# A change to a kernel

A Trainium2 kernel in raw Bass. Each change is traced through the code before it is run; then its result is given, and at the end why.

## The inputs

From the reference program:

~~~python
kernel_name = 'mk_conv_attn_hybrid_d2_conv_nchw1024_r4_63558c'
~~~

The reference program's inputs, by name, type and shape:

~~~text
x: float32 [8, 256, 16, 16]
L0_conv_paddings: int32 [2]
L0_conv_a1_wq: float32 [256, 256]
L0_conv_a1_bq: float32 [256]
L0_conv_a1_wk: float32 [256, 256]
L0_conv_a1_bk: float32 [256]
L0_conv_a1_wv: float32 [256, 256]
L0_conv_a1_bv: float32 [256]
L0_conv_a1_wo: float32 [256, 256]
L0_conv_a1_bo: float32 [256]
L0_conv_a1_bias: float32 [225, 8]
L0_conv_a2_wq: float32 [256, 256]
L0_conv_a2_bq: float32 [256]
L0_conv_a2_wk: float32 [256, 256]
L0_conv_a2_bk: float32 [256]
L0_conv_a2_wv: float32 [256, 256]
L0_conv_a2_bv: float32 [256]
L0_conv_a2_wo: float32 [256, 256]
L0_conv_a2_bo: float32 [256]
L0_conv_a2_bias: float32 [225, 8]
L0_conv_n1_w: float32 [256]
L0_conv_n1_b: float32 [256]
L0_conv_n2_w: float32 [256]
L0_conv_n2_b: float32 [256]
L0_conv_n3_w: float32 [256]
L0_conv_n3_b: float32 [256]
L0_conv_c1_w: float32 [256, 512, 1, 1]
L0_conv_c1_b: float32 [256]
L0_conv_c2_w: float32 [256, 256, 3, 3]
L0_conv_c2_b: float32 [256]
L0_conv_bn_g: float32 [256]
L0_conv_bn_b: float32 [256]
L0_conv_fc1_w: float32 [512, 256]
L0_conv_fc1_b: float32 [512]
L0_conv_fc2_w: float32 [256, 512]
L0_conv_fc2_b: float32 [256]
L1_attn_w_qkv: float32 [256, 768]
L1_attn_w_out: float32 [256, 256]
L1_ffn_gate_w: float32 [8, 256]
L1_ffn_expert_w: float32 [8, 256, 256]
~~~

## The kernel

This version passes the check below. Parts that the changes do not touch are left out, as marked.

~~~python
from contextlib import ExitStack
import concourse.bass as bass
import numpy as np
from concourse import mybir
B, C, HW = 8, 256, 16
TOK = HW * HW
P = 128
HALVES = C // P
TILES = TOK // P
WS = 8
WTOK = WS * WS
NH, HD = 8, 32
HID = 512
L1H, L1D = 16, 16
# ... lines 15 to 20 stand in the diff
EPS = 1e-5
BANK = 512
ITERS = B // 2
VEC = {}
for _name, _n in (("bqk", 8), ("nw", 4), ("nb", 4), ("bv", 4), ("bo", 4), ("c1b", 2), ("c2b", 2), ("bng", 2),
                  ("bnb", 2), ("n3w", 2), ("n3b", 2), ("fc1b", 4)):
    VEC[_name] = (sum(n for _, n in VEC.values()), _n)
NVEC = sum(n for _, n in VEC.values())
CST = {}
for _name, _n in (("ident", P), ("dct", P), ("idct", P), ("dcsum", WTOK), ("causal", P), ("later", P), ("head", L1H), ("before", 64),
                  ("cos", TOK), ("sin", 2 * TOK)):
    CST[_name] = (sum(n for _, n in CST.values()), _n)
# ... lines 33 to 38 stand in the diff
CONV_CHUNKS = 6
CONV_CHUNK = W_CONV // CONV_CHUNKS
SECOND_CHUNKS = B - 2
SECOND_CHUNK = sum(W_SECOND.values()) // SECOND_CHUNKS
assert CONV_CHUNKS * CONV_CHUNK == W_CONV and SECOND_CHUNKS * SECOND_CHUNK == sum(W_SECOND.values())
def build(nc, a, out):
    f32, f16, bf16 = mybir.dt.float32, mybir.dt.float16, mybir.dt.bfloat16
    ALU, ACT, AX = mybir.AluOpType, mybir.ActivationFunctionType, mybir.AxisListType.X
    ds = bass.ds
    scratch = nc.dram_tensor("rope_scratch", [2, 2, 4, P, TOK], f16, kind="Internal").ap()
    keep = ExitStack()
    with keep:
        def sb(stack, name, shape, dt=f32):
            return stack.enter_context(nc.sbuf_tensor(name, shape, dt))
        in_use = []
        def sem(name):
            in_use.append(nc.alloc_semaphore(name=name))
            return in_use[-1]
        def sems(name):
            return [sem(f"{name}{p}") for p in range(2)]
# ... lines 59 to 70 left out
        zst = sb(keep, "zst", [P, HALVES, B, 6])
        small = sb(keep, "small", [P, 64])
        hi, lo = {}, {}
        second = [sb(keep, f"second{x}", [P, SECOND_CHUNKS * SECOND_CHUNK], f16) for x in "hl"]
        c0 = 0
# ... lines 76 to 78 left out
        psum = [keep.enter_context(nc.psum_tensor(f"ps{p}", [P, 4 * BANK], f32)) for p in range(2)]
        def col(name, k=0, n=1):
            return vec[:, VEC[name][0] + k:VEC[name][0] + k + n]
# ... lines 82 to 84 left out
        def bank(p, k, n=1):
            return psum[p][:, k * BANK:(k + n) * BANK]
        shared = dict(f32=f32, f16=f16, bf16=bf16, ALU=ALU, ACT=ACT, AX=AX, ds=ds, hi=hi, lo=lo, psum=psum, sb=sb, sem=sem,
                      sems=sems, col=col, const=const, bank=bank, ident=ident, vec=vec, cst=cst, sbqk=sbqk, identb=identb,
# ... lines 89 to 95 stand in the diff
            windows(nc, a, {**shared, "relb": relb, "ybias": ybias, "second": second})
# ... lines 97 to 112 stand in the diff
    ("dve_queries", -1, 0), ("pe_queries", -1, 0), ("dve_y", 0), ("dve_fold", -1), ("act_queries", -1, 1),
    ("act_out", 0)]
def window_order():
    timed = []
    for k in range(-1, B + 1):
        for n, (name, lag, *which) in enumerate(WINDOW_SLOT):
# ... lines 119 to 127 left out
IMAGE_SLOT = [
# ... lines 129 to 143 left out
    behind = [item[1] for item in IMAGE_SLOT]
# ... lines 145 to 150 left out
def freed(eng, semaphore, value):
    if not (isinstance(value, int) and value <= 0):
        eng.wait_ge(semaphore, value)
# ... lines 154 to 160 left out
def windows(nc, a, k):
    f32, f16, ALU, ACT, AX, ds = k["f32"], k["f16"], k["ALU"], k["ACT"], k["AX"], k["ds"]
    hi, lo, psum, sems, sb, sem = k["hi"], k["lo"], k["psum"], k["sems"], k["sb"], k["sem"]
    col, const, bank, ident = k["col"], k["const"], k["bank"], k["ident"]
    relb, ybias, sbqk, z, zst, vec, cst, small, identb, maskb, laterb, fc2b = (
# ... lines 166 to 171 left out
    with ExitStack() as own:
        def pair(name, shape, dt=f32):
            return [sb(own, f"{name}{p}", shape, dt) for p in R2]
        def one(name, shape, dt=f32):
            return sb(own, name, shape, dt)
# ... lines 177 to 181 left out
        qkh, qkl = pair("qkh", [P, 4, HALVES, TOK], f16), pair("qkl", [P, 4, HALVES, TOK], f16)
# ... lines 183 to 185 left out
            wo, c1, wf = (sb(early, n, [P, 2, 2, C]) for n in ("wo", "c1", "wf"))
        prob = one("prob", [P, 4 * BANK])
        mx = one("mx", [P, 32])
        eh, el = one("eh", [P, 4 * BANK], f16), one("el", [P, 4 * BANK], f16)
# ... lines 190 to 209 stand in the diff
        chunk_loaded = [sem(f"chunk_loaded{n}") for n in range(len(chunks))]
        chunk_hi, chunk_lo, fused_done, wf_ready, wf_hi, wf_lo, fold_done, fold_read, const_step, bias_set = (
# ... lines 212 to 217 stand in the diff
        def weight_chunks(p, i):
            if isinstance(i, int) and i == 0:
# ... lines 220 to 239 stand in the diff
            for name, c, *which in window_order():
                if name in steps:
                    steps[name](c, *which)
        def behind(eng, semaphores, c, n):
            if c > 0:
                eng.wait_ge(semaphores[(c - 1) % 2], ((c - 1) // 2 + 1) * n)
        block = own.enter_context(nc.Block())
        @block.sync
        def _(sp):
# ... lines 249 to 255 left out
            def first(c):
# ... lines 257 to 261 left out
                for n, (name, c0) in enumerate(chunks):
                    sp.dma_start(first_stage[n][:], a[name][:, c0:c0 + CHUNK]).then_inc(chunk_loaded[n], 16)
# ... lines 264 to 266 left out
            def load_weights(c):
                for n, slot, _, width, src, _, _ in weight_chunks(*step_of(c)):
                    freed(sp, weights_split, n - 1)
                    sp.dma_start(stage[slot][:, 0:width], src).then_inc(weights_loaded[slot], 16)
# ... lines 271 to 274 left out
        def _(pe):
# ... lines 276 to 300 left out
            def dct(c):
# ... lines 302 to 304 left out
                if c == 1:
                    pe.wait_ge(fold_read, 1)
# ... lines 307 to 334 left out
            def queries(c, at):
                p, i = step_of(c)
                if c == 0:
# ... lines 338 to 344 stand in the diff
                    for oh in range(HALVES):
                        last = split_products(
                            nc, bank(p, j)[:, oh * TOK:(oh + 1) * TOK],
                            [([w["wqk"][:, (j * 2 + h) * C + oh * P:(j * 2 + h) * C + (oh + 1) * P]
# ... lines 349 to 370 stand in the diff
                pe.wait_ge(biased[p], i * 4 + 4)
                pe.wait_ge(exp_done[p], i * 2 + at + 1)
                for t in range(TILES):
                    for r in range(4):
                        c0 = (at * 2 + t) * BANK + r * P
                        last = nc.tensor.transpose(psum[p][:, c0:c0 + P], prob[:, c0:c0 + P], ident)
                    last.then_inc(et_done[p], 1)
            def weigh(c, at):
# ... lines 379 to 381 left out
                for t in range(TILES):
                    for r in range(4):
                        for n, (e, v) in enumerate([(eh, vh), (eh, vl), (el, vh)]):
                            for hh in range(2):
                                rows = slice(64 * hh, 64 * hh + 64)
                                c0 = (at * 2 + t) * BANK + r * P
# ... lines 388 to 404 left out
            def project(c):
# ... lines 406 to 409 left out
                for oh in range(HALVES):
                    last = split_products(
                        nc, bank(p, 2)[:, oh * TOK:(oh + 1) * TOK],
# ... lines 413 to 433 stand in the diff
                 "pe_project": project, "pe_conv": conv})
        @block.scalar
        def _(act):
            def first_weights(c):
                if c:
                    return
                for n, (name, c0) in enumerate(chunks):
                    act.wait_ge(chunk_loaded[n], 16)
                    nc.scalar.activation(hi[name][:, c0:c0 + CHUNK], first_stage[n][:], ACT.Copy,
                                         scale=S).then_inc(chunk_hi, 1)
                act.wait_ge(vec_loaded, 16)
                nc.scalar.activation(sbqk[:], col("bqk", 0, 8), ACT.Copy, scale=S).then_inc(bias_set, 1)
            def fold(c):
                if c:
                    return
                for at in range(2):
                    act.wait_ge(fused_done, at + 1)
                    nc.scalar.activation(wf[:, at], bank(1, at).rearrange("p (h o) -> p h o", h=HALVES),
                                         ACT.Copy).then_inc(wf_ready, 1)
                act.wait_ge(wf_ready, 2)
                nc.scalar.activation(hi["wfused"][:], wf[:].rearrange("p a h o -> p (a h o)"), ACT.Copy,
                                     scale=S).then_inc(wf_hi, 1)
# ... lines 456 to 466 left out
            def to_channels(c):
# ... lines 468 to 472 left out
                for s in range(2):
                    for h in range(HALVES):
                        nc.scalar.activation(affine[:, s, h, :], bank(p, 1 - s)[:, h * TOK:(h + 1) * TOK],
                                             ACT.Identity, scale=col("nw", s * 2 + h),
                                             bias=col("nb", s * 2 + h)).then_inc(affine_done[p], 1)
# ... lines 478 to 480 left out
                nc.scalar.activation(xh[:], affine[:], ACT.Copy).then_inc(xh_done[p], 1)
            def values(c, at):
# ... lines 483 to 485 left out
                for t in range(TILES):
                    nc.scalar.activation(by_window(vh, p, at, t), v_bank(p, at, t), ACT.Copy)\
                        .then_inc(vh_done[p], 1)
            def queries(c, at):
# ... lines 490 to 496 stand in the diff
                        nc.scalar.activation(qkh[p][:, j, oh, :], bank(p, j)[:, oh * TOK:(oh + 1) * TOK],
                                             ACT.Identity,
                                             bias=sbqk[:, j * 2 + oh:j * 2 + oh + 1]).then_inc(qkh_done[p], 1)
# ... lines 500 to 504 left out
            def turn(c, n):
# ... lines 506 to 508 left out
                nc.scalar.activation(eh[:, n * BANK:(n + 1) * BANK], bank(p, n), ACT.Copy).then_inc(eh_done[p], 1)
            def out_channels(c):
                p, i = step_of(c)
                behind(act, y_done, c, 1)
                act.wait_ge(oc_done[p], i + 1)
                nc.scalar.activation(och[:], bank(p, 0, 2), ACT.Copy).then_inc(och_done[p], 1)
# ... lines 515 to 539 stand in the diff
        @block.gpsimd
        def _(pool):
# ... lines 542 to 549 stand in the diff
                behind(pool, norm_done, c, 1)
                pool.wait_ge(mv_done[p], i + 1)
                nc.gpsimd.tensor_tensor(rstd[:], mv[:, :, 1], eps[:], ALU.add).then_inc(eps_added[p], 1)
                pool.wait_ge(eps_added[p], i + 1)
                nc.gpsimd.tensor_tensor(rstd[:], rstd[:], half[:], ALU.pow).then_inc(rstd_done[p], 1)
                nc.gpsimd.tensor_tensor(centre[:], mv[:, :, 0], minus[:], ALU.mult).then_inc(minus_done[p], 1)
# ... lines 556 to 579 stand in the diff
                return xw[p][:, t, :] if s == 0 else bank(p, 0)[:, t * C:(t + 1) * C]
            def first_weights(c):
                if c:
                    return
                for n, (name, c0) in enumerate(chunks):
                    dve.wait_ge(chunk_hi, n + 1)
                    nc.vector.scalar_tensor_tensor(lo[name][:, c0:c0 + CHUNK], first_stage[n][:], S,
                                                   hi[name][:, c0:c0 + CHUNK], ALU.mult,
                                                   ALU.subtract).then_inc(chunk_lo, 1)
            def fold(c):
                if c:
                    return
                dve.wait_ge(wf_hi, 1)
# ... lines 593 to 601 stand in the diff
                    nc.vector.tensor_scalar(ybias[:, oh, :], const("dcsum"), small[:, oh:oh + 1],
                                            small[:, 4 + oh:5 + oh], ALU.mult, ALU.add)
                nc.vector.tensor_copy(identb[:], const("ident"))
                dve.wait_ge(rest_loaded, 16)
# ... lines 606 to 622 left out
            def to_channels(c):
                p, i = step_of(c)
                dve.wait_ge(xh_done[p], i + 1)
                nc.vector.tensor_tensor(xl[:], affine[:], xh[:], ALU.subtract).then_inc(xl_done[p], 1)
# ... lines 627 to 633 left out
            def queries(c, at):
# ... lines 635 to 637 left out
                for j in (2 * at, 2 * at + 1):
                    dve.wait_ge(qkh_done[p], i * 8 + (j + 2) % 4 * 2 + 2)
                    for oh in range(HALVES):
                        m = j * 2 + oh
                        nc.vector.scalar_tensor_tensor(qkl[p][:, j, oh, :], bank(p, j)[:, oh * TOK:(oh + 1) * TOK],
                                                       sbqk[:, m:m + 1], qkh[p][:, j, oh, :], ALU.add,
                                                       ALU.subtract).then_inc(qkl_done[p], 1)
            def bias(c, at):
                p, i = step_of(c)
                if c == 0:
# ... lines 648 to 654 stand in the diff
                        banks[:, :, n * P:(n + 1) * P], HD ** -0.5 / (S * S), relb[:, at], ALU.mult,
                        ALU.add).then_inc(biased[p], 1)
            def maxima(c, at):
                p, i = step_of(c)
                rows = prob[:].rearrange("p (a g m) -> p a g m", a=2, m=WTOK)
# ... lines 660 to 662 left out
            def shift(c, at):
                p, i = step_of(c)
                rows = prob[:].rearrange("p (a g m) -> p a g m", a=2, m=WTOK)
                dve.wait_ge(max_done[p], i * 2 + at + 1)
                nc.vector.tensor_tensor(rows[:, at], rows[:, at],
                                        mx[:, at * 16:(at + 1) * 16].unsqueeze(2).to_broadcast([P, 16, WTOK]),
                                        ALU.subtract).then_inc(shifted[p], 1)
            def sum_up(c):
                p, i = step_of(c)
                rows = prob[:].rearrange("p (g m) -> p g m", m=WTOK)
                dve.wait_ge(exp_done[p], i * 2 + 2)
                nc.vector.tensor_reduce(sums[:], rows, op=ALU.add, axis=AX).then_inc(sum_done[p], 1)
                dve.wait_ge(sum_done[p], i + 1)
                nc.vector.reciprocal(rs[:], sums[:]).then_inc(recip_done[p], 1)
            def turn(c, n):
                p, i = step_of(c)
                dve.wait_ge(eh_done[p], i * 4 + n + 1)
                nc.vector.tensor_tensor(el[:, n * BANK:(n + 1) * BANK], bank(p, n),
                                        eh[:, n * BANK:(n + 1) * BANK], ALU.subtract).then_inc(el_done[p], 1)
            def weigh(c, at):
# ... lines 683 to 687 left out
                for hh in range(2):
                    pv = bank(p, at * 2 + hh).rearrange("p (t r w d) -> p t r w d", t=2, r=4, w=2)
                    for w in range(2):
                        rows = slice(64 * w, 64 * w + 64)
                        nc.vector.tensor_tensor(
# ... lines 693 to 695 left out
                            ALU.mult).then_inc(o_done[p], 1)
            def out_channels(c):
                p, i = step_of(c)
                dve.wait_ge(och_done[p], i + 1)
# ... lines 700 to 728 stand in the diff
    col, const, bank, ident = k["col"], k["const"], k["bank"], k["ident"]
    z, zst, identb, maskb, laterb, fc2b, scratch, bf16 = (
        k[n] for n in ("z", "zst", "identb", "maskb", "laterb", "fc2b", "scratch", "bf16"))
    R2 = range(2)
# ... lines 733 to 740 left out
    with ExitStack() as own:
        def pair(name, shape, dt=f32):
            return [sb(own, f"{name}{p}", shape, dt) for p in R2]
        def one(name, shape, dt=f32):
            return sb(own, name, shape, dt)
# ... lines 746 to 760 left out
        hh, hl = pair("hh", [P, 4, TOK], f16), pair("hl", [P, 4, TOK], f16)
# ... lines 762 to 779 left out
        xc_loaded, spilled, stacked, stored = (sems(n) for n in ("xc_loaded", "spilled", "stacked", "stored"))
        ln = {n: [sem(f"ln_{n}{m}_") for m in range(3)] for n in ("stats", "mv", "eps", "rstd", "minus", "centre", "norm",
                                                               "tr")}
        (relu_done, t0_done, t0_tr, t1_done, fc2_base, affine2, mlp_hi, mlp_lo, fc1_done, gelu_done, hid_hi, hid_lo,
# ... lines 784 to 786 left out
         half_set, ones_set) = (sem(n) for n in (
# ... lines 788 to 795 left out
        def run(steps):
            for name, c, *which in order:
                if name in steps:
                    steps[name](c, *which)
# ... lines 800 to 809 left out
            def stack(c):
                p = c % 2
                if c == 0:
                    for t in (*qs, *ks):
                        sp.dma_start(t[KSTACK:KROWS], a["zeros"].rearrange("p (h t) -> p h t", h=L1H))\
                            .then_inc(rows_zeroed, 16)
                for n, (part, ready) in enumerate(((rh, rot_hi), (rl, rot_lo))):
                    sp.wait_ge(ready, c + 1)
                    sp.dma_start(scratch[p, n].rearrange("j c t -> c j t"), part[:]).then_inc(spilled[p], 16)
                freed(sp, weights2, (c - 1) * GROUPS)
                sp.wait_ge(spilled[p], (c // 2 + 1) * 32)
                for qk, dst, parts in ((0, qs, (0, 1, 0)), (1, ks, (0, 0, 1))):
                    for n, part in enumerate(parts):
                        for j in range(2):
                            src = scratch[p, part, qk * 2 + j].rearrange("(h d) t -> d h t", h=L1H)
                            r0 = n * L1D + j * 8
                            sp.dma_start(dst[p][r0:r0 + 8], src).then_inc(stacked[p], 16)
# ... lines 827 to 1027 left out
            def stack(c):
                freed(act, spilled[(c - 1) % 2], (c + 1) // 2 * 32)
                act.wait_ge(rot_done, c + 1)
                nc.scalar.activation(rh[:], rot[:], ACT.Copy).then_inc(rot_hi, 1)
# ... lines 1032 to 1090 left out
            def stack(c):
                pool.wait_ge(rope_b, (c + 1) * 4)
                nc.gpsimd.tensor_tensor(rot[:], rot[:], turned[:], ALU.add).then_inc(rot_done, 1)
# ... lines 1094 to 1114 left out
        def _(dve):
# ... lines 1116 to 1233 left out
            def expert(c, e):
# ... lines 1235 to 1237 left out
                for t in range(TILES):
                    if e:
                        dve.wait_ge(acc_done, (c * EXPERTS + e - 1) * 2 + t + 1)
                    nc.vector.scalar_tensor_tensor(acc[c % 2][:, t, :],
                                                   back_bank(e)[:, t * C:(t + 1) * C],
                                                   gate[:, t, e:e + 1], (t3 if e == 0 else acc[c % 2])[:, t, :],
                                                   ALU.mult, ALU.add).then_inc(acc_done, 1)
            nc.vector.tensor_copy(headb[:], const("head").unsqueeze(2).to_broadcast([P, L1H, P])).then_inc(head_set, 1)
            for h in range(HALVES):
                nc.vector.bn_aggr(bn[:, h, 0:2], zst[:, h].rearrange("p b s -> p (b s)")).then_inc(bn_step, 1)
            dve.wait_ge(bn_step, 2)
            nc.vector.tensor_scalar(bn[:, :, 2], bn[:, :, 1], EPS, None, ALU.add).then_inc(bn_step, 1)
            dve.wait_ge(bn_step, 4)
            nc.vector.tensor_tensor(bn[:, :, 3], bn[:, :, 2], col("bng", 0, 2), ALU.mult).then_inc(bn_step, 1)
            dve.wait_ge(bn_step, 5)
            nc.vector.tensor_tensor(bn[:, :, 5], bn[:, :, 0], bn[:, :, 3], ALU.mult).then_inc(bn_step, 1)
            dve.wait_ge(bn_step, 6)
            nc.vector.tensor_tensor(bn[:, :, 4], col("bnb", 0, 2), bn[:, :, 5], ALU.subtract).then_inc(bn_step, 2)
# ... lines 1256 to 1286 left out
def halves(w):
    return w.reshape(-1, P, w.shape[1]).transpose(1, 0, 2)
def layouts(v):
    g = lambda n: np.asarray(v[n])
    L = lambda n: g("L0_conv_" + n)
    cols = lambda x: x.reshape(-1, P).T
# ... lines 1293 to 1301 left out
    stack = lambda ws: np.concatenate([halves(w).reshape(P, -1) for w in ws], 1)
    r["wqk"] = stack([L(n).T for n in ("a1_wq", "a1_wk", "a2_wq", "a2_wk")])
    r["wv"] = stack([L(n).T for n in ("a1_wv", "a2_wv")])
    r["wo"] = stack([L(n) for n in ("a1_wo", "a2_wo")]).reshape(P, 2, 2, C)
# ... lines 1306 to 1312 stand in the diff
    second["wqkv"] = stack([order(w[:, :C]), order(w[:, C:2 * C]), w[:, 2 * C:]])
    second["wout"] = stack([g("L1_attn_w_out")])
    second["wgate"] = stack([g("L1_ffn_gate_w").T])
    second["wexp"] = stack([e.T for e in g("L1_ffn_expert_w")])
# ... lines 1317 to 1339 left out
~~~

## The check

Each version is built for the chip and then run in the instruction-level simulator with its race detector on. The run must end, and the outputs must be finite and agree with the reference within bounds. A version can fail by a data race, a semaphore race, a deadlock, NaN or inf, wrong values, a read of memory that it has not written, or a refusal by the build. The simulator fills memory that was never written with NaN and refuses most reads of bytes that still belong to an earlier tile.

## Change 1, to the kernel above

~~~diff
--- before.py
+++ after.py
@@ -15,6 +15,7 @@
 EXPERTS = 8
 PAD = HW + 2
 TAPS = 9
+ROWS, PAIRS, KINDS = 3, HW // 2, 4
 GROUPS, GH = 4, 4
 S = 256.0
 YS = 16.0
@@ -33,6 +34,7 @@
 NCST = sum(n for _, n in CST.values())
 W_FIRST = {"wqk": 4 * 2 * C, "wv": 2 * 2 * C}
 W_CONV = TAPS * 2 * C
+W_PAIRS = ROWS * 2 * KINDS * C
 W_SECOND = {"wfc1": 2 * HID, "wfc2": 4 * C, "wqkv": 3 * 2 * C, "wout": 2 * C, "wgate": 2 * EXPERTS,
             "wexp": EXPERTS * 2 * C}
 CHUNK = 1024
@@ -89,7 +91,7 @@
                       maskb=maskb, laterb=laterb, fc2b=fc2b, z=z, zst=zst, small=small, scratch=scratch)
         first = ExitStack()
         with first:
-            for name, n in {**W_FIRST, "wconv": W_CONV, "wfused": 2 * 2 * C}.items():
+            for name, n in {**W_FIRST, "wconv": W_PAIRS, "wfused": 2 * 2 * C}.items():
                 hi[name], lo[name] = sb(first, name + "h", [P, n], f16), sb(first, name + "l", [P, n], f16)
             relb = sb(first, "relb", [P, 2, 4, P])
             ybias = sb(first, "ybias", [P, HALVES, WTOK])
@@ -97,16 +99,16 @@
             release_sems()
         images(nc, a, out, shared)
 WINDOW_SLOT = [
-    ("dve_statistics", -1), ("dve_bias", 0, 0), ("dve_bias", 0, 1), ("pe_project", 1), ("pe_scores", 0),
-    ("dve_max", 0, 0), ("dve_max", 0, 1), ("act_queries", 0, 0), ("act_project", 1), ("dve_shift", 0, 0),
+    ("dve_statistics", -1), ("dve_bias", 0, 0), ("dve_bias", 0, 1), ("pe_project", 1), ("pe_scores", 0, 0), ("pe_scores", 0, 1),
+    ("dve_max", 0, 0), ("dve_max", 0, 1), ("act_queries", 0, 0), ("dve_shift", 0, 0),
     ("pe_dct", -1), ("dve_shift", 0, 1), ("pe_fuse", -1), ("pool_deviation", 0), ("dve_sums", 0),
     ("act_normalise", -1), ("pe_conv", 1, 0, 0), ("act_first", -1), ("act_fold", -1), ("act_exp", 0, 0),
-    ("act_exp", 0, 1), ("act_channels", -1), ("act_conv", 1, 0), ("pe_conv", 1, 0, 1), ("pe_conv", 1, 0, 2),
-    ("pool_project", 1), ("dve_first", -1), ("pe_conv", 1, 1, 0), ("pe_channels", -1), ("dve_channels", -1),
+    ("act_exp", 0, 1), ("act_channels", -1), ("pe_conv", 1, 0, 1), ("pe_conv", 1, 0, 2),
+    ("pool_pairs", 1), ("act_project", 1), ("pool_project", 1), ("dve_first", -1), ("pe_conv", 1, 1, 0), ("pe_channels", -1), ("dve_channels", -1),
     ("pe_fold", -1), ("pe_turn", 0, 0), ("act_turn", 0, 0), ("pe_turn", 0, 1), ("dve_turn", 0, 0), ("pe_conv",
     1, 1, 1), ("dve_turn", 0, 1), ("pe_conv", 1, 1, 2), ("pe_values", -1, 0), ("pe_values", -1, 1), ("sp_load",
     -1), ("act_turn", 0, 1), ("dve_conv", 1, 0), ("pool_weights", 0), ("act_turn", 0, 2), ("act_turn", 0, 3),
-    ("act_weights", -1), ("dve_turn", 0, 2), ("act_conv", 1, 1), ("dve_turn", 0, 3), ("dve_conv", 1, 1),
+    ("act_weights", -1), ("dve_turn", 0, 2), ("act_conv", 1), ("pool_conv", 1), ("dve_turn", 0, 3), ("dve_conv", 1, 1), ("dve_zstats", 1),
     ("sp_first", -1), ("dve_weights", -1), ("act_values", -1, 0), ("pe_weigh", 0, 0), ("pe_weigh", 0, 1),
     ("sp_weights", -1), ("pe_queries", -1, 1), ("dve_weigh", 0, 0), ("dve_weigh", 0, 1), ("dve_values", -1, 0),
     ("dve_values", -1, 1), ("dve_queries", -1, 1), ("act_values", -1, 1), ("dve_out", 0), ("pe_out", 0),
@@ -190,20 +192,22 @@
         sums, rs = one("sums", [P, 32]), one("rs", [P, 32])
         o = one("o", [P, 2, TILES, C])
         och, ocl = one("och", [P, 2 * BANK], f16), one("ocl", [P, 2 * BANK], f16)
-        y = one("y", [P, HALVES, TOK])
-        yh, yl = one("yh", [P, HALVES, PAD, PAD], f16), one("yl", [P, HALVES, PAD, PAD], f16)
+        y = one("y", [P, HALVES, PAD, PAD])
+        turned_y = one("turned_y", [P, KINDS, HALVES, PAD, PAIRS])
+        yh, yl = one("yh", [P, KINDS, HALVES, PAD, PAIRS], f16), one("yl", [P, KINDS, HALVES, PAD, PAIRS], f16)
+        inner, mixed = one("inner", [P, 2, HALVES, TOK // 2]), one("mixed", [P, 2, HALVES, TOK // 2])
         half, eps, minus, centre = (sb(own, n, [P, 4]) for n in ("half", "eps", "minus_w", "centre_w"))
         stage = pair("weights_stage", [P, SECOND_CHUNK])
         (x_loaded, dct_done, stats_done, mv_done, eps_added, rstd_done, norm_done, tr_done, affine_done, xh_done,
          xl_done, qk_done, qkh_done, qkl_done, v_done, vh_done, vl_done, scores_done, biased, max_done, shifted,
          exp_done, et_done, eh_done, el_done, pv_done, recip_done, o_done, oc_done, och_done, ocl_done, y_done,
-         y32_done, yh_done, yl_done, conv_done, z_done) = (
+         y32_done, yh_done, yl_done, conv_done) = (
             sems(n) for n in ("x_loaded", "dct_done", "stats_done", "mv_done", "eps_added", "rstd_done", "norm_done",
                               "tr_done", "affine_done", "xh_done", "xl_done", "qk_done", "qkh_done", "qkl_done",
                               "v_done", "vh_done", "vl_done", "scores_done", "biased", "max_done", "shifted",
                               "exp_done", "et_done", "eh_done", "el_done", "pv_done", "recip_done", "o_done",
                               "oc_done", "och_done", "ocl_done", "y_done", "y32_done", "yh_done", "yl_done",
-                              "conv_done", "z_done"))
+                              "conv_done"))
         sum_done = sems("sum_done")
         vec_loaded, cst_loaded, rest_loaded, wo_loaded, tiles_loaded = (
             sem(n) for n in ("vec_loaded", "cst_loaded", "rest_loaded", "wo_loaded", "tiles_loaded"))
@@ -212,6 +216,9 @@
             sem(n) for n in ("chunk_hi", "chunk_lo", "fused_done", "wf_ready", "wf_hi", "wf_lo", "fold_done",
                              "fold_read", "const_step", "bias_set"))
         minus_done, centre_done = sems("minus_done"), sems("centre_done")
+        pairs_done, y_scaled, inner_done, mixed_done, z_ready = (
+            sems(n) for n in ("pairs_done", "y_scaled", "inner_done", "mixed_done", "z_ready"))
+        taps_added, taps_ready = sem("taps_added"), sem("taps_ready")
         pads_set, half_set = sem("pads_set"), sem("half_set")
         weights_loaded = sems("weights_loaded")
         weights_high, weights_scaled, weights_split = sem("weights_high"), sem("weights_scaled"), sem("weights_split")
@@ -220,20 +227,34 @@
                 each = CONV_CHUNKS // 2
                 for n in range(p * each, (p + 1) * each):
                     cols = slice(n * CONV_CHUNK, (n + 1) * CONV_CHUNK)
-                    yield n, n % 2, n // 2, CONV_CHUNK, a["wconv"][:, cols], hi["wconv"][:, cols], lo["wconv"][:, cols]
+                    to = slice(n * KINDS * C, (n + 1) * KINDS * C)
+                    yield n, n % 2, n // 2, CONV_CHUNK, a["wconv"][:, cols], hi["wconv"][:, to], lo["wconv"][:, to]
             else:
                 cols = ds(i * (2 * SECOND_CHUNK) + (p - 2) * SECOND_CHUNK, SECOND_CHUNK)
                 yield (i * 2 + (p - 2 + CONV_CHUNKS), p, i + (CONV_CHUNKS // 2 - 1), SECOND_CHUNK,
                        a["second"][ds(i * (2 * P) + (p - 2) * P, P)],
                        k["second"][0][:, cols], k["second"][1][:, cols])
+        def outer_taps(t):
+            return t[:, 0:CONV_CHUNK].rearrange("p (x o) -> p x o", x=3)[:, 0:3:2]
+        def outer_kinds(w):
+            return w.rearrange("p (k o) -> p k o", k=KINDS)[:, 0:4:3]
+        def inner_taps(t):
+            return t[:, CONV_CHUNK:CONV_CHUNK + 2 * C]
+        def inner_kinds(w):
+            return w[:, C:3 * C]
         def v_bank(p, at, t):
             return bank(p, at)[:, t * TOK:(t + 1) * TOK].rearrange("p (w r d) -> p w r d", w=2, r=4)
         def by_window(v, p, at, t):
             return v[p][:, at, t].rearrange("p r (w d) -> p w r d", w=2)
         def image(im, oh, wi):
             return im[:, oh, 1 + wi * WS:1 + (wi + 1) * WS, 1:1 + HW].rearrange("p x (j y) -> p j x y", j=2)
-        def window_rows(t, oh, wi):
-            return t[:, oh, wi * P:(wi + 1) * P].rearrange("p (j x y) -> p j x y", j=2, x=WS)
+        def window_rows(t, wi):
+            return t[:, wi * P:(wi + 1) * P].rearrange("p (j x y) -> p j x y", j=2, x=WS)
+        rows_of = lambda t: t[:].rearrange("p h r u -> p (h r) u")
+        def kind_bank(p, oh, k):
+            return bank(p, 2 + oh)[:, k * P:(k + 1) * P]
+        def kind_banks(p, k):
+            return psum[p][:].rearrange("p (n c) -> p n c", n=4)[:, 2:4, k * P:(k + 1) * P]
         def step_of(c):
             return c % 2, c // 2
         def run(steps):
@@ -338,7 +359,7 @@
                     pe.wait_ge(chunk_lo, len(chunks))
                 if at:
                     pe.wait_ge(xl_done[p], i + 1)
-                    freed(pe, z_done[p], i * 2)
+                    freed(pe, z_ready[p], i * 2)
                 for j in (2 * at, 2 * at + 1):
                     if at == 0:
                         pe.wait_ge(vl_done[p], i * 2 + j + 1)
@@ -349,22 +370,21 @@
                                for w in (hi, lo)], [x[:, SRC_Q[j], h, :] for x in (xh, xl)])
                              for h in range(HALVES)])
                     last.then_inc(qk_done[p], 1)
-            def scores(c):
+            def scores(c, at):
                 p, i = step_of(c)
                 pe.wait_ge(qkl_done[p], i * 8 + 8)
-                for at in range(2):
-                    for t in range(TILES):
-                        for w in range(2):
-                            tok = slice(t * P + w * WTOK, t * P + (w + 1) * WTOK)
-                            for hh in range(2):
-                                c0 = (at * 2 + t) * P + hh * WTOK
-                                for n, (q, kk) in enumerate([(qkh, qkh), (qkl, qkh), (qkh, qkl)]):
-                                    for r in range(4):
-                                        rows = slice(32 * r, 32 * r + 32)
-                                        last = nc.tensor.matmul(
-                                            bank(p, r)[64 * w:64 * w + 64, c0:c0 + WTOK],
-                                            q[p][rows, at * 2, hh, tok], kk[p][rows, at * 2 + 1, hh, tok],
-                                            start=n == 0, stop=n == 2)
+                for t in range(TILES):
+                    for w in range(2):
+                        tok = slice(t * P + w * WTOK, t * P + (w + 1) * WTOK)
+                        for hh in range(2):
+                            c0 = (at * 2 + t) * P + hh * WTOK
+                            for n, (q, kk) in enumerate([(qkh, qkh), (qkl, qkh), (qkh, qkl)]):
+                                for r in range(4):
+                                    rows = slice(32 * r, 32 * r + 32)
+                                    last = nc.tensor.matmul(
+                                        bank(p, r)[64 * w:64 * w + 64, c0:c0 + WTOK],
+                                        q[p][rows, at * 2, hh, tok], kk[p][rows, at * 2 + 1, hh, tok],
+                                        start=n == 0, stop=n == 2)
                 last.then_inc(scores_done[p], 1)
             def turn(c, at):
                 p, i = step_of(c)
@@ -413,21 +433,21 @@
                         [([w["wfused"][:, n * C + oh * P:n * C + (oh + 1) * P] for w in (hi, lo)],
                           [x[:, n * TOK:(n + 1) * TOK] for x in (och, ocl)]) for n in range(4)])
                 last.then_inc(y_done[p], 1)
-            def conv(c, oh, third):
+            def conv(c, oh, dy):
                 p, i = step_of(c)
                 if c == 0:
-                    pe.wait_ge(weights_split, CONV_CHUNKS // 3 * (third + 1))
-                pe.wait_ge(yl_done[p], i * 4 + 4)
-                for tap in range(third * 3, third * 3 + 3):
-                    dy, dx = divmod(tap, 3)
+                    pe.wait_ge(weights_split, CONV_CHUNKS // 3 * (dy + 1))
+                pe.wait_ge(yl_done[p], i + 1)
+                for k in range(KINDS):
                     for h in range(HALVES):
-                        c0 = (tap * 2 + h) * C + oh * P
+                        c0 = ((dy * 2 + h) * KINDS + k) * C + oh * P
                         for n, (w, im) in enumerate([(hi, yh), (lo, yh), (hi, yl)]):
-                            last = nc.tensor.matmul(bank(p, 2 + oh)[:, 0:TOK], w["wconv"][:, c0:c0 + P],
-                                                    im[:, h, dy:dy + HW, dx:dx + HW],
-                                                    start=(tap, h, n) == (0, 0, 0),
-                                                    stop=(tap, h, n) == (TAPS - 1, HALVES - 1, 2))
-                if third == 2:
+                            last = nc.tensor.matmul(
+                                kind_bank(p, oh, k), w["wconv"][:, c0:c0 + P],
+                                im[:, k, h, dy:dy + HW, :].rearrange("p r u -> p (r u)"),
+                                start=(dy, k, h, n) == (0, 0, 0, 0),
+                                stop=(dy, h, n) == (ROWS - 1, HALVES - 1, 2))
+                if dy == ROWS - 1:
                     last.then_inc(conv_done[p], 1)
             run({"pe_dct": dct, "pe_fuse": fuse, "pe_fold": fold, "pe_channels": to_channels, "pe_values": values,
                  "pe_queries": queries, "pe_scores": scores, "pe_turn": turn, "pe_weigh": weigh, "pe_out": out_channels,
@@ -490,7 +510,7 @@
                 p, i = step_of(c)
                 if c == 0:
                     act.wait_ge(bias_set, 1)
-                freed(act, scores_done[p], i)
+                freed(act, scores_done[p], i * 2)
                 for j in (2 * at, 2 * at + 1):
                     act.wait_ge(qk_done[p], i * 4 + (j + 2) % 4 + 1)
                     for oh in range(HALVES):
@@ -515,25 +535,32 @@
             def project(c):
                 p, i = step_of(c)
                 behind(act, conv_done, c, 2)
-                act.wait_ge(y32_done[p], i * 2 + 2)
+                act.wait_ge(pairs_done[p], i * 3 + 3)
+                nc.scalar.activation(yh[:], turned_y[:], ACT.Copy, scale=YS / (S * S)).then_inc(yh_done[p], 1)
+                nc.scalar.activation(turned_y[:], turned_y[:], ACT.Copy, scale=YS / (S * S)).then_inc(y_scaled[p], 1)
+            def conv(c):
+                p, i = step_of(c)
+                behind(act, mixed_done, c, 2)
+                act.wait_ge(conv_done[p], i * 2 + 2)
                 for oh in range(HALVES):
-                    for wi in range(2):
-                        nc.scalar.activation(image(yh, oh, wi), window_rows(y, oh, wi), ACT.Copy)\
-                            .then_inc(yh_done[p], 1)
-            def conv(c, oh):
-                p, i = step_of(c)
-                act.wait_ge(conv_done[p], i * 2 + oh + 1)
-                nc.scalar.activation(z[:, oh, c * TOK:(c + 1) * TOK], bank(p, 2 + oh)[:, 0:TOK], ACT.Identity,
-                                     scale=1.0 / (S * YS), bias=col("c2b", oh)).then_inc(z_done[p], 1)
+                    nc.scalar.activation(inner[:, 0, oh, :], kind_bank(p, oh, 1), ACT.Identity,
+                                         scale=1.0 / (S * YS), bias=col("c2b", oh)).then_inc(inner_done[p], 1)
+                nc.scalar.activation(inner[:, 1], kind_banks(p, 2), ACT.Copy,
+                                     scale=1.0 / (S * YS)).then_inc(inner_done[p], 1)
             def weights(c):
-                for _, slot, before, width, _, high, _ in weight_chunks(*step_of(c)):
+                for n, slot, before, width, _, high, _ in weight_chunks(*step_of(c)):
                     act.wait_ge(weights_loaded[slot], before * 16 + 16)
-                    nc.scalar.activation(high, stage[slot][:, 0:width], ACT.Copy,
-                                         scale=S).then_inc(weights_high, 1)
-                    if c >= 2:
+                    if c < 2:
+                        nc.scalar.activation(outer_kinds(high), outer_taps(stage[slot]), ACT.Copy,
+                                             scale=S).then_inc(weights_high, 1)
+                        act.wait_ge(taps_ready, n * 2 + 2)
+                        nc.scalar.activation(inner_kinds(high), inner_taps(stage[slot]), ACT.Copy,
+                                             scale=S / 2).then_inc(weights_high, 1)
+                    else:
+                        nc.scalar.activation(high, stage[slot][:, 0:width], ACT.Copy,
+                                             scale=S).then_inc(weights_high, 1)
                         nc.scalar.activation(stage[slot][:, 0:width], stage[slot][:, 0:width], ACT.Copy,
                                              scale=S).then_inc(weights_scaled, 1)
-            act.wait_ge(pads_set, 2)
             run({"act_normalise": normalise, "act_first": first_weights, "act_fold": fold, "act_channels": to_channels, "act_values": values,
                  "act_queries": queries, "act_exp": exponentials, "act_turn": turn, "act_out": out_channels,
                  "act_project": project, "act_conv": conv, "act_weights": weights})
@@ -542,8 +569,7 @@
             nc.gpsimd.memset(half[:], -0.5).then_inc(half_set, 1)
             nc.gpsimd.memset(eps[:], EPS).then_inc(half_set, 1)
             nc.gpsimd.memset(minus[:], -1.0).then_inc(half_set, 1)
-            nc.gpsimd.memset(yh[:], 0.0).then_inc(pads_set, 1)
-            nc.gpsimd.memset(yl[:], 0.0).then_inc(pads_set, 1)
+            nc.gpsimd.memset(y[:], 0.0).then_inc(pads_set, 1)
             pool.wait_ge(half_set, 3)
             def deviation(c):
                 p, i = step_of(c)
@@ -556,24 +582,50 @@
                 pool.wait_ge(rstd_done[p], i + 1)
                 pool.wait_ge(minus_done[p], i + 1)
                 nc.gpsimd.tensor_tensor(centre[:], centre[:], rstd[:], ALU.mult).then_inc(centre_done[p], 1)
+            def pairs(c):
+                p, i = step_of(c)
+                behind(pool, yh_done, c, 1)
+                behind(pool, yl_done, c, 1)
+                pool.wait_ge(y32_done[p], i * 4 + 4)
+                of, to = rows_of(y), turned_y
+                ends = turned_y[:, 0:4:3].rearrange("p k h r u -> p k (h r) u")
+                near = y[:].rearrange("p h r (u e) -> p e (h r) u", e=2)
+                nc.gpsimd.tensor_tensor(ends, near[:, :, :, 0:PAIRS], near[:, :, :, 1:PAIRS + 1],
+                                        ALU.subtract).then_inc(pairs_done[p], 1)
+                odd, even = of[:, :, 1:2 * PAIRS:2], of[:, :, 2:2 * PAIRS + 1:2]
+                nc.gpsimd.tensor_tensor(rows_of(to[:, 1]), odd, even, ALU.add).then_inc(pairs_done[p], 1)
+                nc.gpsimd.tensor_tensor(rows_of(to[:, 2]), even, odd, ALU.subtract).then_inc(pairs_done[p], 1)
             def project(c):
                 p, i = step_of(c)
                 behind(pool, conv_done, c, 2)
-                for oh in range(HALVES):
-                    for wi in range(2):
-                        pool.wait_ge(yh_done[p], i * 4 + oh * 2 + wi + 1)
-                        nc.gpsimd.tensor_tensor(image(yl, oh, wi), window_rows(y, oh, wi),
-                                                image(yh, oh, wi), ALU.subtract).then_inc(yl_done[p], 1)
+                pool.wait_ge(yh_done[p], i + 1)
+                pool.wait_ge(y_scaled[p], i + 1)
+                nc.gpsimd.tensor_tensor(yl[:], turned_y[:], yh[:], ALU.subtract).then_inc(yl_done[p], 1)
+            def conv(c):
+                p, i = step_of(c)
+                behind(pool, z_ready, c, 2)
+                pool.wait_ge(inner_done[p], i * 3 + 3)
+                for n, op in enumerate((ALU.add, ALU.subtract)):
+                    nc.gpsimd.tensor_tensor(mixed[:, n], inner[:, 0], inner[:, 1], op).then_inc(mixed_done[p], 1)
             def weights(c):
-                if c < 2:
-                    return
-                for n, slot, _, width, _, high, low in weight_chunks(*step_of(c)):
+                for n, slot, before, width, _, high, low in weight_chunks(*step_of(c)):
+                    if c < 2:
+                        taps = [stage[slot][:, x * C:(x + 1) * C] for x in range(3)]
+                        total, other = (inner_taps(stage[slot])[:, x * C:(x + 1) * C] for x in range(2))
+                        pool.wait_ge(weights_loaded[slot], before * 16 + 16)
+                        nc.gpsimd.tensor_tensor(total, taps[0], taps[2], ALU.add).then_inc(taps_added, 1)
+                        pool.wait_ge(taps_added, n + 1)
+                        nc.gpsimd.tensor_tensor(other, total, taps[1], ALU.subtract).then_inc(taps_ready, 1)
+                        pool.wait_ge(taps_ready, n * 2 + 1)
+                        nc.gpsimd.tensor_tensor(total, total, taps[1], ALU.add).then_inc(taps_ready, 1)
+                        continue
                     pool.wait_ge(weights_scaled, n - CONV_CHUNKS + 1)
                     for part in range(3):
                         cols = slice(part * width // 3, (part + 1) * width // 3)
                         last = nc.gpsimd.tensor_tensor(low[:, cols], stage[slot][:, cols], high[:, cols], ALU.subtract)
                     last.then_inc(weights_split, 1)
-            run({"pool_deviation": deviation, "pool_project": project, "pool_weights": weights})
+            run({"pool_deviation": deviation, "pool_pairs": pairs, "pool_project": project, "pool_weights": weights,
+                 "pool_conv": conv})
         @block.vector
         def _(dve):
             def tokens(p, s, t):
@@ -593,9 +645,9 @@
                 nc.vector.scalar_tensor_tensor(lo["wfused"][:], wf[:].rearrange("p a h o -> p (a h o)"), S,
                                                hi["wfused"][:], ALU.mult, ALU.subtract).then_inc(wf_lo, 1)
                 dve.wait_ge(fold_done, 1)
-                nc.vector.tensor_scalar(small[:, 0:4], bank(1, 2)[:, 0:4], YS, None, ALU.mult).then_inc(fold_read, 1)
+                nc.vector.tensor_scalar(small[:, 0:4], bank(1, 2)[:, 0:4], S * S, None, ALU.mult).then_inc(fold_read, 1)
                 dve.wait_ge(fold_read, 1)
-                nc.vector.scalar_tensor_tensor(small[:, 4:6], col("c1b", 0, 2), YS, small[:, 2:4], ALU.mult,
+                nc.vector.scalar_tensor_tensor(small[:, 4:6], col("c1b", 0, 2), S * S, small[:, 2:4], ALU.mult,
                                                ALU.add).then_inc(const_step, 1)
                 dve.wait_ge(const_step, 1)
                 for oh in range(HALVES):
@@ -648,7 +700,7 @@
                     dve.wait_ge(tiles_loaded, 32)
                 banks = psum[p][:].rearrange("p (r c) -> p r c", r=4)
                 behind(dve, et_done, c, 4)
-                dve.wait_ge(scores_done[p], i + 1)
+                dve.wait_ge(scores_done[p], i * 2 + 2)
                 for n in (at * 2, at * 2 + 1):
                     nc.vector.scalar_tensor_tensor(
                         prob[:, n * BANK:(n + 1) * BANK].rearrange("p (r c) -> p r c", r=4),
@@ -700,29 +752,39 @@
                 nc.vector.tensor_tensor(ocl[:], bank(p, 0, 2), och[:], ALU.subtract).then_inc(ocl_done[p], 1)
             def y_of(c):
                 p, i = step_of(c)
-                behind(dve, yl_done, c, 4)
+                behind(dve, pairs_done, c, 3)
                 dve.wait_ge(y_done[p], i + 1)
                 for oh in range(HALVES):
-                    nc.vector.scalar_tensor_tensor(
-                        y[:, oh, :].rearrange("p (w t) -> p w t", w=4),
-                        bank(p, 2)[:, oh * TOK:(oh + 1) * TOK].rearrange("p (w t) -> p w t", w=4), YS / (S * S),
-                        ybias[:, oh, :].unsqueeze(1).to_broadcast([P, 4, WTOK]), ALU.mult,
-                        ALU.add).then_inc(y32_done[p], 1)
+                    for wi in range(2):
+                        nc.vector.tensor_tensor(
+                            image(y, oh, wi), window_rows(bank(p, 2)[:, oh * TOK:(oh + 1) * TOK], wi),
+                            ybias[:, oh, :].rearrange("p (x y) -> p x y", x=WS).unsqueeze(1)
+                            .to_broadcast([P, 2, WS, WS]), ALU.add).then_inc(y32_done[p], 1)
             def weights(c):
                 for n, slot, _, width, _, high, low in weight_chunks(*step_of(c)) if c < 2 else ():
-                    dve.wait_ge(weights_high, n + 1)
-                    nc.vector.scalar_tensor_tensor(low, stage[slot][:, 0:width], S, high, ALU.mult,
-                                                   ALU.subtract).then_inc(weights_split, 1)
-            def conv(c, oh):
-                p, i = step_of(c)
-                dve.wait_ge(z_done[p], i * 2 + oh + 1)
-                nc.vector.bn_stats(zst[:, oh, c, :], z[:, oh, c * TOK:(c + 1) * TOK])
-            dve.wait_ge(pads_set, 2)
+                    dve.wait_ge(weights_high, n * 2 + 1)
+                    nc.vector.scalar_tensor_tensor(outer_kinds(low), outer_taps(stage[slot]), S, outer_kinds(high),
+                                                   ALU.mult, ALU.subtract)
+                    dve.wait_ge(weights_high, n * 2 + 2)
+                    nc.vector.scalar_tensor_tensor(inner_kinds(low), inner_taps(stage[slot]), S / 2, inner_kinds(high),
+                                                   ALU.mult, ALU.subtract).then_inc(weights_split, 1)
+            def conv(c, par):
+                p, i = step_of(c)
+                dve.wait_ge(mixed_done[p], i * 2 + par + 1)
+                halves_of = z[:, :, c * TOK + par:(c + 1) * TOK:2]
+                nc.vector.scalar_tensor_tensor(halves_of, kind_banks(p, 3 * par), (1.0 - 2.0 * par) / (S * YS),
+                                               mixed[:, par], ALU.mult, ALU.add).then_inc(z_ready[p], 1)
+            def z_statistics(c):
+                p, i = step_of(c)
+                dve.wait_ge(z_ready[p], i * 2 + 2)
+                for oh in range(HALVES):
+                    nc.vector.bn_stats(zst[:, oh, c, :], z[:, oh, c * TOK:(c + 1) * TOK])
+            dve.wait_ge(pads_set, 1)
             run({"dve_first": first_weights, "dve_fold": fold, "dve_statistics": statistics,
                  "dve_channels": to_channels, "dve_values": values,
                  "dve_queries": queries, "dve_bias": bias, "dve_max": maxima, "dve_shift": shift, "dve_sums": sum_up,
                  "dve_turn": turn, "dve_weigh": weigh, "dve_out": out_channels, "dve_y": y_of,
-                 "dve_weights": weights, "dve_conv": conv})
+                 "dve_weights": weights, "dve_conv": conv, "dve_zstats": z_statistics})
 def images(nc, a, out, k):
     f32, f16, ALU, ACT, AX, ds = k["f32"], k["f16"], k["ALU"], k["ACT"], k["AX"], k["ds"]
     hi, lo, psum, sems, sb, sem = k["hi"], k["lo"], k["psum"], k["sems"], k["sb"], k["sem"]
@@ -1306,7 +1368,8 @@
     c1 = L("c1_w")[:, :, 0, 0]
     r["c1"] = stack([c1[:, :C].T, c1[:, C:].T]).reshape(P, 2, 2, C)
     c2 = L("c2_w")
-    r["wconv"] = stack([c2[:, :, t // 3, t % 3].T for t in range(TAPS)])
+    taps = np.stack([[halves(c2[:, :, dy, dx].T) for dx in range(3)] for dy in range(3)])
+    r["wconv"] = taps.transpose(2, 0, 3, 1, 4).reshape(P, W_CONV)
     second = {"wfc1": stack([L("fc1_w").T]), "wfc2": stack([L("fc2_w").T])}
     w = g("L1_attn_w_qkv")
     order = lambda m: m.reshape(C, L1H, 2, 8).transpose(0, 2, 1, 3).reshape(C, C)
~~~

### Trace

1. Hunks in diff order.
 - Constants: `ROWS, PAIRS, KINDS = 3, 8, 4`; `W_PAIRS` = 3·2·4·256 = 6144.
 - hi/lo `wconv` grow from 4608 to 6144 columns of f16.
 - `WINDOW_SLOT`: scores split by `at`; `act_project` moves behind `act_channels`; new `pool_pairs`, `pool_conv`, `dve_zstats`; one `act_conv`.
 - Buffers: `y` padded to 18×18; `turned_y`, `inner`, `mixed` new; `yh`/`yl` by kind. Semaphores: `z_done` goes; `pairs_done`, `y_scaled`, `inner_done`, `mixed_done`, `z_ready`, `taps_added`, `taps_ready` come.
 - `weight_chunks` and tap/kind helpers; PE queries wait on `z_ready`.
 - PE: scores per `at`, conv by kind into banks 2 and 3.
 - ACT: project, conv, weights; the `pads_set` wait goes.
 - Pool: memset of `y`, pairs, project, conv, weights.
 - DVE: fold scale, bias wait, `y_of`, weights, conv, statistics.
 - Host layout of `wconv`.

2. Is the arithmetic right? `near[e,u]` is y[2u+e], so `ends` holds d0−d2 (kind 0) and d1−d3 (kind 3). Kinds 1 and 2 are d1+d2 and d2−d1. Weights are g0, (g0+g1+g2)/2, (g0−g1+g2)/2, g2: `outer_kinds` 0:4:3, and `S / 2` on `total` and `other`. Output par 0 is m0 + (m1+m2); par 1 is (m1−m2) − m3 through factor 1−2·par. These are the two-output formulas for a three-tap filter. The bias enters once, through `inner[:, 0]`, which both outputs contain.

3. Layout: the host array is [P, dy, h, dx, C]. A chunk is 4608/6 = 768 = 3·C, one (dy, h). `to` is n·1024, and the conv reads `((dy * 2 + h) * KINDS + k) * C`, the same place. `SECOND_CHUNK` is 8208/6 = 1368; `inner_taps` ends at 768+512 = 1280, inside the stage.

4. Does one `start` per bank suffice? Four kinds take 4·128 = 512 columns, a full bank. The Trainium skill's PSUM page says the first flagged matmul clears the written bits of the whole 2 KiB bank on its quadrants, and an unflagged one overwrites where the bit is clear. Only (dy,k,h,n) = (0,0,0,0) starts, first in the bank, so by the written bits alone kinds 1 to 3 overwrite and then add.

5. Bank reuse: queries at=1 rewrite banks 2 and 3 after `freed(pe, z_ready[p], i * 2)`. `z_ready` gains 2 per image after `mixed_done`, which follows all three `inner_done`, so both ACT's and DVE's reads are finished. Scores increments: two per image, `i * 2 + 2` in bias and `i * 2` in ACT queries. The counts agree.

6. Buffer reuse: pairs waits `yh_done` and `yl_done` of the image before; `y_of` waits `pairs_done` ·3. `y_done` and `pads_set` guard `y`. The removed ACT `pads_set` wait guarded `yh`, which nothing memsets now; all of `yh` is written by one activation. No race appears here.

7. Queue order. `for k in range(-1, B + 1)` with lag −1 needing k=−1 for image 0, and lag 1 needing k=B for image B−1, gives c = k − lag. The body of `window_order` after that loop header is left out; the printed list order is taken for each engine. Each queue is in order, so a blocked wait stops what follows.

8. Weights, first trips. `("pool_weights", 0)` puts pool weights(1) in slot 1. `("act_weights", -1)` and `("dve_weights", -1)` put ACT and DVE weights(1) in slot 0. Before the change Pool returned at `if c < 2: return`, so this lag did not matter for c=0,1.
 - c=0: chunks 0..2. ACT weights(0) in slot −1 waits `taps_ready` 2; Pool gives it in slot 0 after deviation(0), which needs only `mv_done` of image 0, from `dve_statistics` early in slot −1. It can proceed.
 - c=1: chunks 3..5. ACT, slot 0, n=3: `act.wait_ge(taps_ready, n * 2 + 2)` = 8. c=0 supplied 6. The other 2 come from Pool weights(1), slot 1.

9. Can Pool reach weights(1)? Its list in slot 1 is deviation(1), pairs(0), project(0), weights(1). pairs(0) waits `y32_done[p], i * 4 + 4` = 4, from DVE `("dve_y", 0)`, image 0, at the end of slot 0. On DVE, `dve_weights` for c=1 stands earlier in slot 0 and waits `weights_high, n * 2 + 2` = 8 for n=3. c=0 gave 6 and ACT's outer activation gives 7; the 8th follows the `taps_ready` 8 wait. So ACT waits for Pool, Pool for DVE's `y_of(0)`, and DVE for ACT: a closed cycle.

10. Second arm: project(0) on Pool waits `yh_done`, from `act_project(0)` in ACT slot 1, behind ACT weights(1) of slot 0. The same stall arises without the DVE arm.

11. Does the moved `act_project` stand by itself? In slot 1 PE has `pe_conv(0,0,0)` ahead of `pe_channels(2)`, and conv waits `yl_done`, hence `yh_done` from `act_project(0)`. ACT now has `act_channels(2)` ahead of `act_project(0)`. The ACT function reads `bank(p, 1 - s)`; its wait lines are left out, though a `tr_done` wait on PE's transposes is what its data suggest. If so, this is another cycle; formerly `act_project` stood first. The verdict does not need it.

12. A further order: `act_normalise(2)` in slot 1 precedes `act_project(0)`, while Pool's deviation(2) sits in slot 2 behind project(0). ACT's normalise waits are left out, so this also stays supporting only.

13. Remaining places: `kind_banks` and `tensor_tensor` on Pool touch only SBUF on Pool; PSUM operands are on ACT and DVE, one per instruction. Growth is about 6 KiB for `wconv` and about 11 KiB for the image buffers; the total cannot be formed from the printed allocations.

14. Weighing: arithmetic, counts and reuse hold. The cycle of steps 8 and 9 rests on printed waits and on the printed slot order, holds on every timing, and stops the run before any output. The one reservation is the unprinted end of `window_order`. The forecast is a hang at the second image's convolution weights.

Verdict before the run: it deadlocks (chance of passing: 10 in 100).

### Result

The version deadlocked.

~~~text
DeadlockException: Deadlock detected!
simulate(): machine quiescent with 60 timeline(s) still parked — deadlock:
  core 0 I-5524: parked on SemWait { wait: SyncWait { sync_type: semaphore, id: 207, ant_name: Some("taps_ready"), wait_mode: sem_ge_imm, wait_value: Some(8), wait_reg: None }, receive_overhead_ns: 8 }
  core 0 I-6045: parked on SemWait { wait: SyncWait { sync_type: semaphore, id: 164, ant_name: Some("y32_done0"), wait_mode: sem_ge_imm, wait_value: Some(4), wait_reg: None }, receive_overhead_ns: 35 }
[cut]
~~~

## Why change 1 failed

Another version passed the same check. Against the failing version:

~~~diff
--- before.py
+++ after.py
@@ -101,15 +101,15 @@
 WINDOW_SLOT = [
     ("dve_statistics", -1), ("dve_bias", 0, 0), ("dve_bias", 0, 1), ("pe_project", 1), ("pe_scores", 0, 0), ("pe_scores", 0, 1),
     ("dve_max", 0, 0), ("dve_max", 0, 1), ("act_queries", 0, 0), ("dve_shift", 0, 0),
-    ("pe_dct", -1), ("dve_shift", 0, 1), ("pe_fuse", -1), ("pool_deviation", 0), ("dve_sums", 0),
-    ("act_normalise", -1), ("pe_conv", 1, 0, 0), ("act_first", -1), ("act_fold", -1), ("act_exp", 0, 0),
+    ("pe_dct", -1), ("dve_shift", 0, 1), ("pe_fuse", -1), ("pool_deviation", -1), ("dve_sums", 0),
+    ("act_project", 1), ("act_normalise", -1), ("pe_conv", 1, 0, 0), ("act_first", -1), ("act_fold", -1), ("act_exp", 0, 0),
     ("act_exp", 0, 1), ("act_channels", -1), ("pe_conv", 1, 0, 1), ("pe_conv", 1, 0, 2),
-    ("pool_pairs", 1), ("act_project", 1), ("pool_project", 1), ("dve_first", -1), ("pe_conv", 1, 1, 0), ("pe_channels", -1), ("dve_channels", -1),
+    ("pool_pairs", 1), ("pool_project", 1), ("dve_first", -1), ("pe_conv", 1, 1, 0), ("pe_channels", -1), ("dve_channels", -1),
     ("pe_fold", -1), ("pe_turn", 0, 0), ("act_turn", 0, 0), ("pe_turn", 0, 1), ("dve_turn", 0, 0), ("pe_conv",
     1, 1, 1), ("dve_turn", 0, 1), ("pe_conv", 1, 1, 2), ("pe_values", -1, 0), ("pe_values", -1, 1), ("sp_load",
-    -1), ("act_turn", 0, 1), ("dve_conv", 1, 0), ("pool_weights", 0), ("act_turn", 0, 2), ("act_turn", 0, 3),
+    -1), ("act_turn", 0, 1), ("dve_conv", 1, 0), ("act_turn", 0, 2), ("act_turn", 0, 3),
     ("act_weights", -1), ("dve_turn", 0, 2), ("act_conv", 1), ("pool_conv", 1), ("dve_turn", 0, 3), ("dve_conv", 1, 1), ("dve_zstats", 1),
-    ("sp_first", -1), ("dve_weights", -1), ("act_values", -1, 0), ("pe_weigh", 0, 0), ("pe_weigh", 0, 1),
+    ("sp_first", -1), ("pool_weights", -1), ("dve_weights", -1), ("act_values", -1, 0), ("pe_weigh", 0, 0), ("pe_weigh", 0, 1),
     ("sp_weights", -1), ("pe_queries", -1, 1), ("dve_weigh", 0, 0), ("dve_weigh", 0, 1), ("dve_values", -1, 0),
     ("dve_values", -1, 1), ("dve_queries", -1, 1), ("act_values", -1, 1), ("dve_out", 0), ("pe_out", 0),
     ("dve_queries", -1, 0), ("pe_queries", -1, 0), ("dve_y", 0), ("dve_fold", -1), ("act_queries", -1, 1),
@@ -446,7 +446,7 @@
                                 kind_bank(p, oh, k), w["wconv"][:, c0:c0 + P],
                                 im[:, k, h, dy:dy + HW, :].rearrange("p r u -> p (r u)"),
                                 start=(dy, k, h, n) == (0, 0, 0, 0),
-                                stop=(dy, h, n) == (ROWS - 1, HALVES - 1, 2))
+                                stop=(dy, k, h, n) == (ROWS - 1, KINDS - 1, HALVES - 1, 2))
                 if dy == ROWS - 1:
                     last.then_inc(conv_done[p], 1)
             run({"pe_dct": dct, "pe_fuse": fuse, "pe_fold": fold, "pe_channels": to_channels, "pe_values": values,
~~~

The message reports a deadlock, with queues parked on semaphore waits. `taps_ready` at 8 is ACT's `act.wait_ge(taps_ready, n * 2 + 2)` with n = 3, the first chunk of `weights(1)`. `y32_done0` at 4 is Pool's `pool.wait_ge(y32_done[p], i * 4 + 4)` in `pairs(0)`.

Chunks 0 to 2 raise `taps_ready` to 6. The next two increments come from Pool's `weights(1)`. `("pool_weights", 0)` puts it in slot 1, behind `pairs(0)` and `project(0)`, while `("act_weights", -1)` and `("dve_weights", -1)` put theirs in slot 0. `pairs(0)` needs `y_of(0)`. On DVE that stands behind `weights(1)`, which needs `weights_high` at 8, and ACT stops at 7. Past that arm, `project(0)` needs `yh_done` from ACT's slot 1, behind the same stuck wait.

The repair's `("pool_weights", -1)` before `("dve_weights", -1)` puts Pool's `weights(1)` in slot 0, ahead of `pairs(0)`, which breaks this cycle. Moving `act_project` before `act_normalise`, and `("pool_deviation", -1)`, likely remove further cycles (not run separately).

The deciding rule comes from the code: each engine runs its list in order. A chip would likely hang too (not run); the Trainium skill's hang page lists an unsatisfiable set of semaphore waits among the usual causes.

The trace in hindsight. The forecast was right, and for the real cause. Steps 8 and 9 decided it: 6 supplied against 8 awaited, and 7 reached on `weights_high` against 8. Both waits in the message match them.

No step that the verdict needs is false. Step 13 words one point wrongly: `kind_banks` is a view of PSUM that only ACT and DVE read, while Pool's `tensor_tensor` operands are all in SBUF. Recounted: chunk 4608/6 = 768, second chunk 8208/6 = 1368, four kinds 512 columns, `wconv` growth 6144 bytes, image buffers 11264 bytes.

Step 7 rested on the unprinted end of `window_order`; the parked pair supports its order. Steps 11 and 12 rested on unprinted ACT waits, and the result does not settle them. The passing version moves `act_project` ahead of both `act_normalise` and `act_channels`, so neither suspected cycle remains there in that form.

To carry over. When an engine's helper gains work for iterations it used to skip, recheck its slot lag against the engines that wait on it, and list what its in-order queue must finish first.
